# A change to a kernel

A Trainium2 kernel in raw Bass. Each change is traced through the code before it is run; then its result is given, and at the end why.

## The reference

~~~python
import numpy as np
import jax
import jax.numpy as jnp
def _softmax(x, axis=-1):
    return jax.nn.softmax(x, axis=axis)
def _gelu(x):
    return jax.nn.gelu(x, approximate=True)
def _silu(x):
    return jax.nn.silu(x)
def _sigmoid(x):
    return jax.nn.sigmoid(x)
def _layernorm(x, axis=-1, eps=1e-05):
    m = jnp.mean(x, axis=axis, keepdims=True)
    v = jnp.var(x, axis=axis, keepdims=True)
    return (x - m) / jnp.sqrt(v + eps)
def _scatter_add(tgt, idx, src, axis=0):
    return tgt.at[idx].add(src)
def _segment_sum(src, seg, n):
    return jax.ops.segment_sum(src, seg, n)
kernel_name = 'mk_recurrent_d1_jaxref_r8_34bced'
def setup_inputs(seed: int=0):
    np.random.seed(seed)
    _w = jnp.asarray
    def _L0_attn_setup():
        import jax, jax.numpy as jnp
        import numpy as np
        HIDDEN = 256
        KEY = 256
        EPS = 1e-05
        key = jax.random.key(seed)
        k1, k2, k3 = jax.random.split(key, 3)
        B, S = (4, 256)
        x = jax.random.normal(k1, (B, S, HIDDEN), dtype=jnp.float32)
        bq = 1.0 / np.sqrt(HIDDEN)
        qkv = jax.random.uniform(k2, (HIDDEN, KEY * 3), minval=-bq, maxval=bq, dtype=jnp.float32)
        bo = 1.0 / np.sqrt(KEY)
        o_proj = jax.random.uniform(k3, (KEY, HIDDEN), minval=-bo, maxval=bo, dtype=jnp.float32)
        gamma = jnp.ones((HIDDEN,), dtype=jnp.float32)
        beta = jnp.zeros((HIDDEN,), dtype=jnp.float32)
        return {'x': x, 'qkv': qkv, 'o_proj': o_proj, 'gamma': gamma, 'beta': beta}
    _L0_attn_in = _L0_attn_setup()
    def _L0_ffn_setup():
        import jax, jax.numpy as jnp
        import numpy as np
        B, S, H = (2, 64, 256)
        E, I, K = (64, 176, 6)
        NS = 2
        SH_I = I * NS
        key = jax.random.key(seed)
        ks = jax.random.split(key, 6)
        s = 0.02
        return {'hidden_states': jax.random.normal(ks[0], (B, S, H), jnp.float32), 'gate_w': jax.random.normal(ks[1], (E, H), jnp.float32) * s, 'experts_w1': jax.random.normal(ks[2], (E, I, H), jnp.float32) * s, 'experts_w2': jax.random.normal(ks[3], (E, H, I), jnp.float32) * s, 'shared_gate_up': jax.random.normal(ks[4], (2 * SH_I, H), jnp.float32) * s, 'shared_down': jax.random.normal(ks[5], (H, SH_I), jnp.float32) * s}
    _L0_ffn_in = _L0_ffn_setup()
    _d = {'L0_attn_x': _L0_attn_in['x'], 'L0_attn_qkv': _L0_attn_in['qkv'], 'L0_attn_o_proj': _L0_attn_in['o_proj'], 'L0_attn_gamma': _L0_attn_in['gamma'], 'L0_attn_beta': _L0_attn_in['beta'], 'L0_ffn_gate_w': _L0_ffn_in['gate_w'], 'L0_ffn_experts_w1': _L0_ffn_in['experts_w1'], 'L0_ffn_experts_w2': _L0_ffn_in['experts_w2'], 'L0_ffn_shared_gate_up': _L0_ffn_in['shared_gate_up'], 'L0_ffn_shared_down': _L0_ffn_in['shared_down']}
    _x0 = _d['L0_attn_x']
    _d['L0_attn_x'] = jax.random.normal(jax.random.fold_in(jax.random.key(seed), 1), (8, 256, 256), dtype=_x0.dtype)
    del _x0
    return _d
def reference(L0_attn_x, L0_attn_qkv, L0_attn_o_proj, L0_attn_gamma, L0_attn_beta, L0_ffn_gate_w, L0_ffn_experts_w1, L0_ffn_experts_w2, L0_ffn_shared_gate_up, L0_ffn_shared_down):
    def _L0_attn_ref(x, qkv, o_proj, gamma, beta):
        import jax, jax.numpy as jnp
        import numpy as np
        HIDDEN = 256
        KEY = 256
        EPS = 1e-05
        residual = x
        mu = jnp.mean(x, axis=-1, keepdims=True)
        var = jnp.mean((x - mu) ** 2, axis=-1, keepdims=True)
        x_norm = (x - mu) / jnp.sqrt(var + EPS) * gamma + beta
        q = x_norm @ qkv[:, :KEY]
        k = x_norm @ qkv[:, KEY:2 * KEY]
        v = x_norm @ qkv[:, 2 * KEY:]
        scale = 1.0 / jnp.sqrt(jnp.float32(KEY))
        scores = jnp.einsum('bsk,btk->bst', q, k) * scale
        S_len = x.shape[1]
        causal = jnp.tril(jnp.ones((S_len, S_len), dtype=bool))
        scores = jnp.where(causal[None], scores, -jnp.inf)
        attn = jax.nn.softmax(scores, axis=-1)
        out = attn @ v
        out = out @ o_proj
        return out + residual
    def _L0_ffn_ref(hidden_states, gate_w, experts_w1, experts_w2, shared_gate_up, shared_down):
        import jax, jax.numpy as jnp
        import numpy as np
        B, S, H = (2, 64, 256)
        E, I, K = (64, 176, 6)
        NS = 2
        SH_I = I * NS
        orig_shape = hidden_states.shape
        x = hidden_states.reshape(-1, orig_shape[-1])
        router_logits = x @ gate_w.T
        probs = jax.nn.softmax(router_logits, axis=-1)
        topk_w, topk_idx = jax.lax.top_k(probs, K)
        topk_w = topk_w / jnp.sum(topk_w, axis=-1, keepdims=True)
        combine = jnp.sum(jax.nn.one_hot(topk_idx, E, dtype=x.dtype) * topk_w[..., None], axis=1)
        h = jax.nn.silu(jnp.einsum('th,eih->tei', x, experts_w1))
        y = jnp.einsum('tei,ehi->teh', h, experts_w2)
        routed_out = jnp.einsum('teh,te->th', y, combine)
        gu = x @ shared_gate_up.T
        g, u = jnp.split(gu, 2, axis=-1)
        shared_out = jax.nn.silu(g) * u @ shared_down.T
        return (routed_out + shared_out).reshape(orig_shape)
    x = L0_attn_x
    xn = _layernorm(x, axis=-1)
    s = _L0_attn_ref(xn, L0_attn_qkv, L0_attn_o_proj, L0_attn_gamma, L0_attn_beta)
    g = _silu(_L0_ffn_ref(xn, L0_ffn_gate_w, L0_ffn_experts_w1, L0_ffn_experts_w2, L0_ffn_shared_gate_up, L0_ffn_shared_down))
    x = x + s * g
    return x
_drawn_inputs = setup_inputs
def setup_inputs(seed=0):
    import zlib
    import numpy as np
    out = dict(_drawn_inputs(seed))
    spreads = {'L0_attn_gamma': (1.0, 0.6), 'L0_attn_beta': (0.0, 0.8)}
    factors = {'L0_attn_qkv': 8.0,
     'L0_attn_o_proj': 8.0,
     'L0_ffn_gate_w': 6.305,
     'L0_ffn_experts_w1': 5.911,
     'L0_ffn_experts_w2': 5.885,
     'L0_ffn_shared_gate_up': 5.643,
     'L0_ffn_shared_down': 5.642}
    for name, (base, spread) in spreads.items():
        noise = np.random.default_rng([zlib.crc32(name.encode()), seed]).standard_normal(out[name].shape)
        drawn = base * np.exp(spread * noise) if base else spread * noise
        out[name] = jnp.asarray(drawn.astype(out[name].dtype))
    for name, factor in factors.items():
        out[name] = (out[name] * factor).astype(out[name].dtype)
    return out
~~~

## The kernel

This version passes the check below. Parts that the changes do not touch are left out, as marked.

~~~python
from contextlib import ExitStack
import concourse.bass as bass
from concourse import mybir
F32 = mybir.dt.float32
F16 = mybir.dt.float16
BF16 = mybir.dt.bfloat16
I32 = mybir.dt.int32
U32 = mybir.dt.uint32
ALU = mybir.AluOpType
ACT = mybir.ActivationFunctionType
AX_X = mybir.AxisListType.X
P = 128
def gated_moe_attention(nc, x, qkv_t, o_proj, gamma_beta, gate_t, w1_t, w2_main, w2_rest,
                        shared_up_t, shared_down_t, out):
    T, H = x.shape
    E, _, HC, I = w1_t.shape
    NT = T // P
    NB = 8
    S = T // NB
# ... lines 20 to 23 left out
    SI = shared_down_t.shape[0]
    SC = (SI + P - 1) // P
    SW = [min(P, SI - m * P) for m in range(SC)]
    GROUPS, GT = 4, NT // 4
# ... lines 28 to 37 left out
    with ExitStack() as ctx:
        def sb(name, shape, dt=F32):
            return ctx.enter_context(nc.sbuf_tensor(name, [P] + shape, dt))
# ... lines 41 to 44 left out
        bank = [ctx.enter_context(nc.psum_tensor(f"bank{i}", [P, 512], F32)) for i in range(8)]
        ident = sb("ident", [P])
        before = sb("before", [P], BF16)
# ... lines 48 to 59 left out
        select_a = sb("select_a", [RA, RA], F16)
        gb = sb("gb", [2, HC])
# ... lines 62 to 72 stand in the diff
        stats = sb("stats", [GT, 6])
        stats2 = sb("stats2", [NT, 6])
# ... lines 75 to 113 left out
        mean_var2 = sb("mean_var2", [NT, 2])
        rstd2 = sb("rstd2", [NT])
# ... lines 116 to 121 stand in the diff
        idx_sb = [[sb(f"idx_sb{c}{i}", [2], U32) for i in range(2)] for c in range(2)]
        used = {0: 0, 1: 0}
        def room(which, n):
            space = (space_a, space_b)[which]
            start = used[which]
            used[which] = start + n
            assert used[which] <= NT * RA * E // 2
            return space[:, start:start + n]
        y_sb = [room(0, 4 * H).rearrange("p (i s d) -> p i s d", i=2, s=2) for _ in range(2)]
        xg = [[room(0, 2 * H).rearrange("p (s d) -> p s d", s=2) for _ in range(2)] for _ in range(2)]
        hid = [room(0, 3 * P) for _ in range(2)]
        th = [room(0, 3 * P) for _ in range(2)]
        xg_t = [room(0, HC * SLOTS).rearrange("p (c s) -> p c s", c=HC) for _ in range(2)]
        used[0] = 0
        yg = [room(0, 2 * K * H).rearrange("p (s k d) -> p s k d", s=2, k=K) for _ in range(2)]
        z_sb = room(0, 2 * H).rearrange("p (s d) -> p s d", s=2)
        z_t = room(0, HC * S).rearrange("p (c s) -> p c s", c=HC)
        g_t = room(0, HC * S).rearrange("p (c s) -> p c s", c=HC)
        vo = room(1, 2 * H).rearrange("p (s d) -> p s d", s=2)
# ... lines 141 to 149 stand in the diff
        gated = room(1, 2 * H)
        out_sb = [room(1, 2 * H) for _ in range(2)]
# ... lines 152 to 157 left out
        x_in = [sem(f"x_in{g}") for g in range(GROUPS)]
        qkv_in, o_in, gb_in, gate_in, up_in = sem("qkv_in"), sem("o_in"), sem("gb_in"), sem("gate_in"), sem("up_in")
        pool_const, dve_const = sem("pool_const"), sem("dve_const")
        const_ready = sem("const_ready")
        wqk_done, wqk_ready = sem("wqk_done"), sem("wqk_ready")
        ln_step, var_ready, rstd_step, rstd_ready = sem("ln_step"), sem("var_ready"), sem("rstd_step"), sem("rstd_ready")
        xn_ready, xn_stored = sem("xn_ready"), sem("xn_stored")
        xnt_done, xnt_ready = sem("xnt_done"), sem("xnt_ready")
# ... lines 166 to 170 left out
        own_step, spread_ready, spread_done, slots_ready = (sem(n) for n in ("own_step", "spread_ready", "spread_done", "slots_ready"))
# ... lines 172 to 178 left out
        round_stored, extra_clear = sem("round_stored"), sem("extra_clear")
        gathers_begun, stores_begun, hot_a_begun = sem("gathers_begun"), sem("stores_begun"), sem("hot_a_begun")
# ... lines 181 to 187 left out
        gu_done, tg_ready, hg_step, hs_ready = sem("gu_done"), sem("tg_ready"), sem("hg_step"), sem("hs_ready")
        down_done, down_read, routed_step, ffn_th_ready = sem("down_done"), sem("down_read"), sem("routed_step"), sem("ffn_th_ready")
# ... lines 190 to 194 left out
        def rounds(eng, experts, again):
            experts(0)
            eng.wait_ge(most_ready, 1)
            n = eng.value_load(most_int[0:1, 0:1], min_val=1, max_val=T)
            with eng.If(n > SLOTS):
                with eng.Fori(1, ROUNDS) as r:
                    with eng.If(n > r * SLOTS):
                        again(r)
        def batches(body, eng):
            body(0, 0, 0)
            with eng.Fori(0, NB // 2 - 1) as j:
                body(2 * j + 1, 1, j)
                body(2 * j + 2, 0, j)
            body(NB - 1, 1, NB // 2 - 1)
        @block.sync
# ... lines 210 to 215 stand in the diff
                sp.dma_start(w1_sb[c][:], w1_t[bass.ds(2 * p, 2), :, :, :].rearrange("o p c i -> p o c i")).then_inc(w1_in[c], 16)
            def load_w2(p, c, np):
                for i in range(2):
                    sp.wait_ge(y_done[i], np)
                sp.dma_start(w2_sb[c][:], w2_main[bass.ds(2 * p, 2), :, :].rearrange("o p d -> p o d")).then_inc(w2_in[c], 16)
                rest = w2_rest[bass.ds(2 * p, 2), :, :].rearrange("o p d -> p o d")
                sp.dma_start(w2r_sb[c][0:IR, :, 0, :], rest).then_inc(w2_in[c], 16)
                sp.dma_start(w2r_sb[c][64:64 + IR, :, 1, :], rest).then_inc(w2_in[c], 16)
            def store_y(p, c, np):
                for i in range(2):
                    sp.wait_ge(y_ready[i], np)
                rows = y_rows[bass.ds(2 * p * SLOTS, 2 * SLOTS), :].rearrange("(o t p) d -> p o t d", o=2, p=P)
                sp.dma_start(rows, y_sb[c][:]).then_inc(y_stored[c], 16)
            def first_weights(r):
                sp.wait_ge(w2r_clear, 2)
# ... lines 231 to 233 left out
            def experts(r):
# ... lines 235 to 242 left out
                sp.wait_ge(xn_stored, 16 * GROUPS)
                for c in range(2):
                    sp.wait_ge(y_stored[c], 16 * (E // 4) * (r + 1))
                sp.sem_inc(round_stored, 1)
            def again(r):
                first_weights(r)
                sp.wait_ge(extra_done, NT * r)
                sp.sem_inc(stores_begun, 1)
                experts(r)
            for g in range(GROUPS):
# ... lines 253 to 262 stand in the diff
                for i in range(2):
                    sp.wait_ge(out_ready[i], j + 1)
                    sp.dma_start(out_tiles[:, bass.ds(2 * (2 * j + i), 2), :],
                                 out_sb[i].rearrange("p (s d) -> p s d", s=2)).then_inc(out_stored[i], 16)
            for i in range(2):
                sp.wait_ge(out_stored[i], 16 * (NB // 2))
            sp.wait_ge(xn_stored, 16 * GROUPS)
        @block.gpsimd
        def _(pool):
# ... lines 272 to 292 left out
            def rstd_of(g):
                ts = slice(g * GT, (g + 1) * GT)
                pool.wait_ge(var_ready, g + 1)
                pool.tensor_scalar(var_eps[:, ts], mean_var[:, ts, 1], EPS, None, ALU.add).then_inc(rstd_step, 1)
                pool.wait_ge(rstd_step, g + 1)
                pool.tensor_tensor(rstd[:, ts], var_eps[:, ts], minus_half[:, ts], ALU.pow).then_inc(rstd_ready, 1)
            def count_before(g):
                pool.wait_ge(chosen_ready, g + 1)
                for t in range(g * GT, (g + 1) * GT):
                    if t:
                        pool.wait_ge(before_step, t)
                    pool.tensor_tensor(chosen_before[:, t + 1, :], chosen_before[:, t, :], chosen[:, t, :],
                                       ALU.add).then_inc(before_step, 1)
            rstd_of(0)
            rstd_of(1)
# ... lines 308 to 316 stand in the diff
                pool.wait_ge(idx_ready[c][i], n + 1)
                pool.wait_ge(xg_t_done[c][i], n)
                pool.sem_inc(gathers_begun, 1)
                for h in range(2):
                    pool.indirect_dma_start(xg[c][i][:, h, :], None, xn_rows,
                                            bass.IndirectOffsetOnAxis(ap=idx_sb[c][i][:, h:h + 1], axis=0)).then_inc(xg_in[c][i], 16)
            def experts(r):
                pool.wait_ge(xn_stored, 16 * GROUPS)
                pool.wait_ge(slots_ready, r + 1)
                pool.sem_inc(gathers_begun, 1)
# ... lines 327 to 330 left out
            def gather_extra(r):
                with pool.Fori(0, NT) as t:
                    n = r * NT + t
                    pool.wait_ge(extra_in, K * 16 * n)
                    pool.tensor_copy(yi_sb[0][:, 0:1, :], y_row[:, bass.ds(t, 1), :]).then_inc(extra_idx_ready, 1)
# ... lines 336 to 338 left out
                    pool.sem_inc(gathers_begun, 1)
                    for k in range(K):
                        pool.indirect_dma_start(yg[0][:, 0, k, :], None, y_rows,
                                                bass.IndirectOffsetOnAxis(ap=yi_sb[0][:, 0, k:k + 1], axis=0)).then_inc(extra_in, 16)
# ... lines 343 to 347 left out
            pool.tensor_scalar(var_eps[:], mean_var2[:, :, 1], EPS, None, ALU.add).then_inc(rstd2_step, 1)
            pool.tensor_scalar(minus_mean2[:], mean_var2[:, :, 0], -1.0, None, ALU.mult).then_inc(rstd2_step, 1)
# ... lines 350 to 352 left out
            pool.tensor_tensor(shift2[:], minus_mean2[:], rstd2[:], ALU.mult).then_inc(shift2_ready, 1)
            pool.wait_ge(fin_done, 1)
            pool.wait_ge(rounds_done, 1)
            with pool.Fori(0, NB // 2) as j:
                for i in range(2):
                    pool.wait_ge(yg_in[i], 2 * K * 16 * j)
                    pool.tensor_copy(yi_sb[i][:], y_row[:, bass.ds(2 * (2 * j + i), 2), :]).then_inc(yi_ready[i], 1)
                    pool.wait_ge(yi_ready[i], j + 1)
                    pool.wait_ge(combined[i], j)
                    pool.sem_inc(gathers_begun, 1)
                    for s in range(2):
                        for k in range(K):
                            pool.indirect_dma_start(yg[i][:, s, k, :], None, y_rows,
                                                    bass.IndirectOffsetOnAxis(ap=yi_sb[i][:, s, k:k + 1], axis=0)).then_inc(yg_in[i], 16)
# ... lines 367 to 372 left out
        def _(act):
            act.dma_start(gate_sb[:], gate_t).then_inc(gate_in, 16)
# ... lines 375 to 380 stand in the diff
                               hot_b[:, bass.ds(t, 1), :, :, :].rearrange("p o g b e -> p (o g b e)"), ACT.Copy,
                               scale=token_no[:, bass.ds(t, 1)]).then_inc(hot_b_scaled, 1)
            for g in range(GROUPS):
                for u in range(2):
                    act.wait_ge(xnt_done, 2 * g + u + 1)
                    t = g * GT + 2 * u
# ... lines 387 to 399 stand in the diff
                act.copy(xg_t[i][:].rearrange("p c s -> p (c s)"), bank[i][:]).then_inc(xg_t_ready[i], 1)
                act.wait_ge(up_done[i], n + 1)
                act.wait_ge(hid_ready[i], n)
                act.activation(th[i][:], bank[2 + i][:, 0:3 * P], ACT.Tanh, scale=0.5).then_inc(th_ready[i], 1)
            def experts(r):
                with act.Fori(0, E // 4) as j:
# ... lines 406 to 420 left out
            def z_evac(b):
                act.wait_ge(zt_done, b + 1)
                act.wait_ge(scores_done, b)
                for c in range(HC):
                    ins = act.activation(z_t[:, c, :], bank[3][:, c * S:(c + 1) * S], ACT.Identity,
                                         bias=gb[:, 1, c:c + 1], scale=gb[:, 0, c:c + 1])
                ins.then_inc(zt_ready, 1)
            def g_evac(b):
                act.wait_ge(gt_done, b + 1)
                act.copy(g_t.rearrange("p c s -> p (c s)"), bank[1][:]).then_inc(gt_ready, 1)
            def vo_evac(b):
# ... lines 432 to 443 stand in the diff
            def batch(b, i, n):
                first, last = (isinstance(b, int) and b == v for v in (0, NB - 1))
                if not last:
# ... lines 447 to 450 left out
                act.activation(probs[:, 0:P], scores[:, 0:P], ACT.Exp, bias=row_bias[:, 0:1], scale=SCALE,
# ... lines 452 to 462 stand in the diff
                    g_evac(b + 1)
                if not first:
                    ffn_tanh(b - 1, 1 - i, n)
                if not last:
# ... lines 467 to 470 left out
            z_evac(0)
# ... lines 472 to 476 left out
        def _(dve):
# ... lines 478 to 495 left out
            def normalise(g):
                dve.wait_ge(rstd_ready, g + 1)
                for t in range(g * GT, (g + 1) * GT):
                    ins = dve.tensor_scalar(xn_all[:, t, :], x_all[:, t, :], mean_var[:, t, 0:1], rstd[:, t:t + 1],
                                            ALU.subtract, ALU.mult)
                ins.then_inc(xn_ready, 1)
# ... lines 502 to 507 stand in the diff
                ins.then_inc(route_step, 1)
                dve.wait_ge(route_step, rs[0])
            def route(g):
# ... lines 511 to 517 left out
                dve.tensor_scalar(neg_max[:, ts], top8[:, ts, 0], -1.0, None, ALU.mult).then_inc(top_ready, 1)
# ... lines 519 to 523 left out
            def rank(g):
# ... lines 525 to 527 left out
                dve.scalar_tensor_tensor(out=rank_int[:, ts], in0=flat(chosen), scalar=-float(BIG),
                                         in1=bank[4 + g // 2][:, (g % 2) * GT * E:(g % 2 + 1) * GT * E],
                                         op0=ALU.mult, op1=ALU.add).then_inc(rank_step, 1)
# ... lines 531 to 555 left out
            dve.tensor_reduce(same_expert[:], ident[:].rearrange("p (a e) -> p e a", a=RA), AX_X, ALU.add).then_inc(dve_const, 1)
            dve.tensor_reduce(partition_a[:], ident[:].rearrange("p (a e) -> p a e", a=RA), AX_X, ALU.add).then_inc(dve_const, 1)
# ... lines 558 to 572 left out
            rank(1)
            route(2)
# ... lines 575 to 583 stand in the diff
                dve.scalar_tensor_tensor(out=hid[i][:], in0=th[i][:], scalar=1.0, in1=bank[2 + i][:, 0:3 * P],
                                         op0=ALU.add, op1=ALU.mult).then_inc(hid_ready[i], 1)
# ... lines 586 to 589 left out
            def finish(r, t):
                n = 6 * (NT * r + t)
                row = lambda a: a[:, bass.ds(t, 1), :].rearrange("p o e -> p (o e)")
                ranks = rank_int[:, bass.ds(t * E, E)]
                dve.wait_ge(exp_ready, GROUPS)
# ... lines 595 to 601 left out
                dve.scalar_tensor_tensor(out=f_k1[:], in0=row(chosen), scalar=ABOVE, in1=f_slot[:],
                                         op0=ALU.mult, op1=ALU.subtract).then_inc(fin_step, 1)
# ... lines 604 to 616 left out
                dve.tensor_scalar(row(weight)[:, 0:K], f_wk[:, 0:K], f_inv[:, 0:1], 0.5, ALU.mult, ALU.mult).then_inc(fin_step, 1)
            def place_slots(r):
                n = 4 * r
                for h in range(2):
                    dve.wait_ge(hot_a_read, 2 * r + h + 1)
                    dve.tensor_tensor(own[:, h * 512:(h + 1) * 512].rearrange("p (g e) -> p g e", e=EG),
                                      bank[6 + h][:].rearrange("p (g e) -> p g e", e=EG),
                                      same_expert[:].unsqueeze(1).broadcast_to([P, 64, EG]), ALU.mult).then_inc(own_step, 1)
                dve.wait_ge(own_step, n + 2)
                with nc.allow_low_precision(reason="one number below 2048 among zeros"):
                    dve.tensor_reduce(lists[:], own[:].rearrange("p (g e) -> p g e", e=EG), AX_X, ALU.add).then_inc(own_step, 1)
                dve.wait_ge(own_step, n + 3)
                dve.tensor_tensor(spread, lists[:].rearrange("p (g b) -> p g b", g=E // EG).unsqueeze(2).broadcast_to([P, E // EG, RA, RA]),
                                  select_a[:].unsqueeze(1).broadcast_to([P, E // EG, RA, RA]), ALU.mult).then_inc(spread_ready, 1)
                dve.wait_ge(spread_done, r + 1)
                dve.tensor_copy(slot_token[:], bank[6][:, 0:2 * E].rearrange("p (h e) -> p h e", h=2)).then_inc(slots_ready, 1)
# ... lines 633 to 638 stand in the diff
                        y_evac(u, 0, n0 + 2 * t + u, m0 + t)
                        if not (isinstance(t, int) and t == NT - 1 and u == 1):
# ... lines 641 to 643 left out
                def statistics2(t):
                    for u in range(2):
                        ins = dve.bn_stats(stats2[:, bass.ds(2 * t + u, 1), :].rearrange("p o d -> p (o d)"),
                                           xn_all[:, bass.ds(2 * t + u, 1), :].rearrange("p o d -> p (o d)"))
                    ins.then_inc(stats2_step, 1)
                if isinstance(r, int):
# ... lines 650 to 656 left out
                    with dve.Fori(NT // 2, NT - 1) as t:
                        four(t)
                else:
                    with dve.Fori(0, NT - 1) as t:
# ... lines 661 to 666 stand in the diff
                    dve.wait_ge(extra_in, K * 16 * (n + 1))
                    dve.wait_ge(extra_step, K * n)
                    dve.tensor_copy(wk_sb[:, 0:1, 0:K], weight[:, bass.ds(t, 1), 0:K]).then_inc(extra_step, 1)
                    for k in range(K):
                        dve.wait_ge(extra_step, K * n + k + 1)
                        dve.scalar_tensor_tensor(out=total, in0=yg[0][:, 0, k, :], scalar=wk_sb[:, 0, k:k + 1], in1=total,
                                                 op0=ALU.mult, op1=ALU.add).then_inc(extra_step if k < K - 1 else extra_done, 1)
            def again(r):
                add_extra(r - 1)
                dve.tensor_scalar(round_rank_a[:].rearrange("p t e -> p (t e)"), rank_a[:].rearrange("p t e -> p (t e)"),
                                  round_a[:, bass.ds(r, 1)], None, ALU.subtract).then_inc(own_step, 1)
                dve.wait_ge(own_step, 4 * r)
                dve.sem_inc(hot_a_begun, 1)
                with dve.Fori(0, NT) as t:
# ... lines 681 to 684 left out
            dve.wait_ge(extra_clear, 1)
            dve.wait_ge(count_done, 1)
# ... lines 687 to 692 stand in the diff
                dve.wait_ge(scores_done, b + 1)
                dve.wait_ge(probs_ready, b)
                dve.tensor_tensor(scores, bank[3][:, 0:3 * P], causal[:], ALU.add).then_inc(scores_read, 1)
                dve.wait_ge(scores_read, b + 1)
                dve.tensor_reduce(row_max[:, 0:1], scores[:, 0:P], AX_X, ALU.max)
# ... lines 698 to 720 stand in the diff
                for q in rows:
# ... lines 722 to 731 stand in the diff
                for s in range(2):
                    ins = dve.scalar_tensor_tensor(out=att[:, s * H:(s + 1) * H], in0=bank[6][:, s * H:(s + 1) * H],
                                                   scalar=row_inv[:, s:s + 1],
                                                   in1=xn_all[:, bass.ds(2 * b + s, 1), :].rearrange("p o d -> p (o d)"),
                                                   op0=ALU.mult, op1=ALU.add)
# ... lines 737 to 741 left out
            def final(b, i, n):
                dve.wait_ge(ffn_th_ready, b + 1)
                dve.scalar_tensor_tensor(out=gated, in0=ffn_th, scalar=1.0, in1=ffn.rearrange("p s d -> p (s d)"),
                                         op0=ALU.add, op1=ALU.mult).then_inc(final_step, 1)
                dve.wait_ge(pv_read, b + 1)
                dve.wait_ge(final_step, 2 * b + 1)
                dve.tensor_tensor(gated, gated, att, ALU.mult).then_inc(final_step, 1)
                dve.wait_ge(final_step, 2 * b + 2)
                dve.wait_ge(out_stored[i], 16 * n)
                dve.scalar_tensor_tensor(out=out_sb[i], in0=gated, scalar=0.5,
                                         in1=x_all[:, bass.ds(2 * b, 2), :].rearrange("p s d -> p (s d)"),
                                         op0=ALU.mult, op1=ALU.add).then_inc(out_ready[i], 1)
# ... lines 754 to 777 stand in the diff
            attended(NB - 1)
            final(NB - 1, 1, NB // 2 - 1)
        @block.tensor
        def _(pe):
            def product(t, first=False, last=False):
                for g in range(E // EG):
                    ins = pe.matmul(bank[6 + g // 4][:, (g % 4) * P:(g % 4 + 1) * P],
                                    hot_a[:, bass.ds(t, 1), g, :, :].rearrange("p o a e -> p (o a e)"),
                                    hot_b[:, bass.ds(t, 1), g, :, :].rearrange("p o b e -> p (o b e)"),
                                    start=first and g % 4 == 0, stop=last, skip_group_check=True)
                    if last and g % 4 == 3:
                        ins.then_inc(hot_a_read, 1)
            def rank(g):
                dst = bank[4 + g // 2][:, (g % 2) * GT * E:(g % 2 + 1) * GT * E]
# ... lines 792 to 803 left out
            def logits_of(g):
                pe.wait_ge(xn_ready, g + 1)
                for u in range(2):
                    if g:
                        pe.wait_ge(xnt_ready, 2 * (g - 1) + u + 1)
# ... lines 809 to 815 left out
                for i in range(GT):
                    t = g * GT + i
                    pe.wait_ge(xnt_ready, 2 * g + i // 2 + 1)
                    for c in range(HC):
# ... lines 820 to 836 stand in the diff
                for h in range(2):
                    for g in range(E // EG):
# ... lines 839 to 871 left out
            def experts(r):
                n0, m0 = r * (E // 2), r * (E // 4)
                def steps(j, c, last=False):
# ... lines 875 to 877 left out
                    if not last:
                        transpose_x(d, 0, n + 1, m_next)
                    down(c, 0, n, m)
                    if not last:
                        up(d, 0, n + 1, m_next)
                        transpose_x(d, 1, n + 1, m_next)
                    down(c, 1, n, m)
# ... lines 885 to 890 stand in the diff
                steps(E // 4 - 1, 0)
                steps(E // 4 - 1, 1, last=True)
# ... lines 893 to 896 left out
            def again(r):
# ... lines 898 to 900 left out
                with pe.Fori(1, NT - 1) as t:
# ... lines 902 to 906 left out
                product(NT - 1, last=True)
                place_slots(r)
                experts(r)
# ... lines 910 to 930 stand in the diff
                pe.wait_ge(z_ready, b + 1)
                pe.wait_ge(scores_read, b)
                for s in range(2):
                    for c in range(HC):
                        ins = pe.transpose(bank[3][:, c * S + s * P:c * S + (s + 1) * P], z_sb[:, s, c * P:(c + 1) * P], ident[:])
                ins.then_inc(zt_done, 1)
# ... lines 937 to 944 left out
            def vo_of(b):
                pe.wait_ge(vo_ready, b)
                for s in range(2):
                    for k in range(HC):
                        ins = pe.matmul(bank[2][:, s * H:(s + 1) * H], z_t[:, k, s * P:(s + 1) * P], wvo[:, k, :],
                                        start=k == 0, stop=k == HC - 1)
                ins.then_inc(vo_done, 1)
            def scores_of(b):
                pe.wait_ge(gt_ready, b + 1)
                for s in range(2):
                    cols = (slice(0, P), slice(P, 3 * P))[s]
                    for k in range(HC):
# ... lines 957 to 979 stand in the diff
                    ins = pe.transpose(bank[0][:, m * P:(m + 1) * P], probs[:, m * P:(m + 1) * P], ident[:])
                ins.then_inc(pt_done, 1)
                if not last:
# ... lines 983 to 985 left out
                pe.wait_ge(pv_read, b)
# ... lines 987 to 1003 stand in the diff
            scores_of(0)
            batches(batch, pe)
def kernel(L0_attn_x, L0_attn_qkv, L0_attn_o_proj, L0_attn_gamma, L0_attn_beta, L0_ffn_gate_w,
# ... lines 1007 to 1011 left out
    B, S, H = x.shape
    HC = H // P
# ... lines 1014 to 1016 left out
    E, I, _ = w1.shape
# ... lines 1018 to 1038 left out
~~~

## The check

Each version is built for the chip and then run in the instruction-level simulator with its race detector on. The run must end, and the outputs must be finite and agree with the reference within bounds. A version can fail by a data race, a semaphore race, a deadlock, NaN or inf, wrong values, a read of memory that it has not written, or a refusal by the build. The simulator fills memory that was never written with NaN and refuses most reads of bytes that still belong to an earlier tile.

## Change 1, to the kernel above

~~~diff
--- before.py
+++ after.py
@@ -62,11 +62,11 @@
         gate_sb = sb("gate_sb", [HC, E])
         wqk = sb("wqk", [HC, H])
         wvo = sb("wvo", [HC, H])
-        shared_sb = sb("shared_sb", [2 * HC * SI + SC * H])
-        up_sb = shared_sb[:, 0:2 * HC * SI].rearrange("p (c i) -> p c i", c=HC)
-        down_sb = shared_sb[:, 2 * HC * SI:].rearrange("p (m d) -> p m d", m=SC)
-        qkv_sb = shared_sb[:, 0:3 * HC * H].rearrange("p (w c d) -> p w c d", w=3, c=HC)
-        o_sb = shared_sb[:, 3 * HC * H:4 * HC * H].rearrange("p (c d) -> p c d", c=HC)
+        up_sb = sb("up_sb", [HC, 2 * SI])
+        down_sb = sb("down_sb", [SC, H])
+        tg = [sb(f"tg{c}", [S]) for c in range(2)]
+        hg = [sb(f"hg{c}", [S]) for c in range(2)]
+        hs = sb("hs", [SC, S])
         x_all = sb("x_all", [NT, H])
         xn_all = sb("xn_all", [NT, H])
         xn_t = sb("xn_t", [HC, T])
@@ -116,6 +116,8 @@
         minus_mean2 = sb("minus_mean2", [NT])
         shift2 = sb("shift2", [NT])
         extra = sb("extra", [NT, H])
+        qkv_sb = extra[:, 2:2 + 3 * HC, :].rearrange("p (w c) d -> p w c d", w=3)
+        o_sb = extra[:, 2 + 3 * HC:2 + 4 * HC, :]
         w1_sb = [sb(f"w1_sb{c}", [2, HC, I]) for c in range(2)]
         w2_sb = [sb(f"w2_sb{c}", [2, H]) for c in range(2)]
         w2r_sb = [sb(f"w2r_sb{c}", [2, 2, H]) for c in range(2)]
@@ -141,9 +143,6 @@
         scores = room(1, 3 * P)
         probs = room(1, 3 * P)
         probs_t = room(1, 3 * P)
-        tg = [room(1, S) for _ in range(2)]
-        hg = [room(1, S) for _ in range(2)]
-        hs = room(1, SC * S).rearrange("p (m s) -> p m s", m=SC)
         ffn = room(1, 2 * H).rearrange("p (s d) -> p s d", s=2)
         ffn_th = room(1, 2 * H)
         att = room(1, 2 * H)
@@ -210,6 +209,9 @@
         def _(sp):
             for g in range(GROUPS):
                 sp.dma_start(x_all[:, g * GT:(g + 1) * GT, :], x_tiles[:, g * GT:(g + 1) * GT, :]).then_inc(x_in[g], 16)
+            sp.dma_start(up_sb[:], shared_up_t).then_inc(up_in, 16)
+            for m in range(SC):
+                sp.dma_start(down_sb[0:SW[m], m, :], shared_down_t[m * P:m * P + SW[m], :]).then_inc(up_in, 16)
             def load_w1(p, c, np):
                 for i in range(2):
                     sp.wait_ge(up_done[i], np)
@@ -253,10 +255,6 @@
                 sp.wait_ge(xn_ready, g + 1)
                 sp.dma_start(xn_tiles[:, g * GT:(g + 1) * GT, :], xn_all[:, g * GT:(g + 1) * GT, :]).then_inc(xn_stored, 16)
             first_weights(0)
-            sp.wait_ge(wqk_done, 2)
-            sp.dma_start(up_sb, shared_up_t).then_inc(up_in, 16)
-            for m in range(SC):
-                sp.dma_start(down_sb[0:SW[m], m, :], shared_down_t[m * P:m * P + SW[m], :]).then_inc(up_in, 16)
             rounds(sp, experts, again)
             sp.sem_inc(rounds_done, 1)
             with sp.Fori(0, NB // 2) as j:
@@ -308,9 +306,11 @@
             rstd_of(2)
             count_before(0)
             rstd_of(3)
-            for g in range(1, GROUPS):
-                count_before(g)
-            pool.memset(extra[:], 0.0).then_inc(extra_clear, 1)
+            count_before(1)
+            count_before(2)
+            count_before(3)
+            pool.wait_ge(wqk_done, 2)
+            pool.memset(extra[:, 2:NT - 2, :], 0.0).then_inc(extra_clear, 1)
             def gather_x(e, c, i, n):
                 pool.wait_ge(xg_in[c][i], 32 * n)
                 pool.tensor_copy(idx_sb[c][i][:], slot_token[:, :, bass.ds(e, 1)].rearrange("p h o -> p (h o)")).then_inc(idx_ready[c][i], 1)
@@ -375,6 +375,12 @@
             act.dma_start(qkv_sb, qkv_t).then_inc(qkv_in, 16)
             act.dma_start(o_sb, o_proj.rearrange("(c p) n -> p c n", p=P)).then_inc(o_in, 16)
             act.dma_start(gb[:], gamma_beta).then_inc(gb_in, 16)
+            def gate_tanh(v, c, m, src):
+                q = SC * v + m
+                act.wait_ge(gu_done, q + 1)
+                if not isinstance(q, int) or q >= 2:
+                    act.wait_ge(hs_ready, q - 1)
+                act.activation(tg[c][0:SW[m], :], src[0:SW[m], 0:S], ACT.Tanh, scale=0.5).then_inc(tg_ready, 1)
             def scale_b(t, n):
                 act.wait_ge(hot_b_ready, n + 1)
                 act.activation(hot_b[:, bass.ds(t, 1), :, :, :].rearrange("p o g b e -> p (o g b e)"),
@@ -387,13 +393,19 @@
                     act.copy(xn_t[:, :, t * P:(t + 2) * P], bank[u][:].rearrange("p (c s) -> p c s", c=HC)).then_inc(xnt_ready, 1)
                 if g:
                     exps(act, g - 1)
+            for w, dst in enumerate((wqk, wvo)):
+                act.wait_ge(wqk_done, w + 1)
+                act.copy(dst[:].rearrange("p c n -> p (c n)"), bank[w][:]).then_inc(wqk_ready, 1)
             for g in range(GROUPS):
                 for t in range(g * GT, (g + 1) * GT):
                     scale_b(t, t)
+                if g < SC:
+                    gate_tanh(0, g % 2, g, bank[g % 2])
             exps(act, GROUPS - 1)
-            for w, dst in enumerate((wqk, wvo)):
-                act.wait_ge(wqk_done, w + 1)
-                act.copy(dst[:].rearrange("p c n -> p (c n)"), bank[w][:]).then_inc(wqk_ready, 1)
+            act.wait_ge(down_done, 1)
+            act.activation(extra[:, 0:2, :].rearrange("p s d -> p (s d)"), bank[1][:], ACT.Copy, scale=0.5).then_inc(down_read, 1)
+            for m in range(SC):
+                gate_tanh(1, (SC + m) % 2, m, bank[7 - m % 2])
             def expert(c, i, n, m):
                 act.wait_ge(xg_t_done[c][i], m + 1)
                 act.wait_ge(up_done[i], n)
@@ -432,12 +444,6 @@
                 act.wait_ge(vo_done, b + 1)
                 act.wait_ge(pv_done, b)
                 act.copy(vo.rearrange("p s d -> p (s d)"), bank[2][:]).then_inc(vo_ready, 1)
-            def gate_tanh(b, i, m):
-                c = (SC * i + m) % 2
-                act.wait_ge(gu_done, SC * b + m + 1)
-                if not (isinstance(b, int) and b == 0 and m < 2):
-                    act.wait_ge(hs_ready, SC * b + m - 1)
-                act.activation(tg[c][0:SW[m], :], bank[4 + c][0:SW[m], 0:S], ACT.Tanh, scale=0.5).then_inc(tg_ready, 1)
             def ffn_tanh(b, i, n):
                 act.wait_ge(combined[i], n + 1)
                 act.activation(ffn_th, ffn.rearrange("p s d -> p (s d)"), ACT.Tanh, scale=0.5).then_inc(ffn_th_ready, 1)
@@ -452,11 +458,13 @@
                                accum_out=row_sum[:, 0:1])
                 act.activation(probs[:, P:3 * P], scores[:, P:3 * P], ACT.Exp, bias=row_bias[:, 1:2], scale=SCALE,
                                accum_out=row_sum[:, 1:2]).then_inc(probs_ready, 1)
-                gate_tanh(b, i, 0)
-                gate_tanh(b, i, 1)
-                if not last:
-                    z_evac(b + 1)
-                gate_tanh(b, i, 2)
+                shared = not (first or last)
+                for m in range(SC):
+                    c = (SC * (1 - i) + m) % 2
+                    if m == SC - 1 and not last:
+                        z_evac(b + 1)
+                    if shared:
+                        gate_tanh(b + 1, c, m, bank[4 + c])
                 act.wait_ge(pt_done, b + 1)
                 act.copy(probs_t, bank[0][:, 0:3 * P]).then_inc(pt_ready, 1)
                 if not last:
@@ -502,6 +510,16 @@
             def by_group(ranks, t):
                 return (ranks[:, bass.ds(t, 1), :].rearrange("p o (g e) -> p (o g) e", e=EG).unsqueeze(2)
                         .broadcast_to([P, E // EG, RA, EG]))
+            def shared_hidden(v, c, m, src):
+                q, w = SC * v + m, SW[m]
+                dve.wait_ge(tg_ready, q + 1)
+                if not isinstance(q, int) or q >= 2:
+                    dve.wait_ge(hs_ready, q - 1)
+                dve.scalar_tensor_tensor(out=hg[c][0:w, :], in0=tg[c][0:w, :], scalar=1.0, in1=src[0:w, 0:S],
+                                         op0=ALU.add, op1=ALU.mult).then_inc(hg_step, 1)
+                dve.wait_ge(hg_step, q + 1)
+                dve.wait_ge(down_done, v)
+                dve.tensor_tensor(hs[0:w, m, :], hg[c][0:w, :], src[0:w, S:2 * S], ALU.mult).then_inc(hs_ready, 1)
             rs = [0]
             def step(ins):
                 rs[0] += 1
@@ -575,9 +593,12 @@
             one_hots(1)
             rank(2)
             route(3)
+            shared_hidden(0, 0, 0, bank[0])
             one_hots(2)
             rank(3)
+            shared_hidden(0, 1, 1, bank[1])
             one_hots(3)
+            shared_hidden(0, 0, 2, bank[0])
             def hidden(i, n):
                 dve.wait_ge(th_ready[i], n + 1)
                 dve.wait_ge(y_done[i], n)
@@ -633,6 +654,9 @@
             def experts(r):
                 n0, m0 = r * (E // 2), r * (E // 4)
                 hidden(0, n0)
+                if isinstance(r, int):
+                    dve.wait_ge(down_done, 2)
+                    dve.tensor_scalar(extra[:, NT - 2:NT, :].rearrange("p s d -> p (s d)"), bank[6][:], 0.5, None, ALU.mult).then_inc(down_read, 1)
                 def four(t):
                     for u in range(2):
                         hidden(1, n0 + 2 * t + u)
@@ -661,6 +685,8 @@
                         four(t)
                 four(NT - 1)
             def add_extra(r):
+                dve.wait_ge(down_read, 2)
+                dve.sem_inc(hot_a_begun, 1)
                 with dve.Fori(0, NT) as t:
                     total = extra[:, bass.ds(t, 1), :].rearrange("p o d -> p (o d)")
                     n = r * NT + t
@@ -687,6 +713,8 @@
             dve.tensor_reduce(most[:], bank[2][:, 0:E], AX_X, ALU.max).then_inc(count_read, 1)
             dve.wait_ge(count_read, 1)
             dve.tensor_copy(most_int[:], most[:]).then_inc(most_ready, 1)
+            for m in range(SC):
+                shared_hidden(1, (SC + m) % 2, m, bank[7 - m % 2])
             rounds(dve, experts, again)
             dve.memset(wk_sb[:], 0.0).then_inc(fin_done, 1)
             def softmax_head(b):
@@ -698,23 +726,16 @@
                 dve.tensor_reduce(row_max[:, 1:2], scores[:, P:3 * P], AX_X, ALU.max).then_inc(max_ready, 1)
                 dve.wait_ge(max_ready, b + 1)
                 dve.tensor_scalar(row_bias[:], row_max[:], -SCALE, None, ALU.mult).then_inc(bias_ready, 1)
-            def shared_hidden(b, i, m):
-                c, w = (SC * i + m) % 2, SW[m]
-                dve.wait_ge(tg_ready, SC * b + m + 1)
-                if not isinstance(b, int) or SC * b + m >= 2:
-                    dve.wait_ge(hs_ready, SC * b + m - 1)
-                dve.scalar_tensor_tensor(out=hg[c][0:w, :], in0=tg[c][0:w, :], scalar=1.0, in1=bank[4 + c][0:w, 0:S],
-                                         op0=ALU.add, op1=ALU.mult).then_inc(hg_step, 1)
-                dve.wait_ge(hg_step, SC * b + m + 1)
-                dve.wait_ge(down_done, b)
-                dve.tensor_tensor(hs[0:w, m, :], hg[c][0:w, :], bank[4 + c][0:w, S:2 * S], ALU.mult).then_inc(hs_ready, 1)
+            def in_extra(b):
+                return isinstance(b, int) and b in (0, NB - 1)
             def add_shared(b):
-                dve.wait_ge(down_done, b + 1)
                 dve.wait_ge(ffn_th_ready, b)
                 dve.wait_ge(final_step, 2 * b)
-                dve.scalar_tensor_tensor(out=ffn.rearrange("p s d -> p (s d)"), in0=bank[7][:], scalar=0.5,
-                                         in1=extra[:, bass.ds(2 * b, 2), :].rearrange("p s d -> p (s d)"),
-                                         op0=ALU.mult, op1=ALU.add).then_inc(down_read, 1)
+                if not in_extra(b):
+                    dve.wait_ge(down_done, b + 2)
+                    dve.scalar_tensor_tensor(out=ffn.rearrange("p s d -> p (s d)"), in0=bank[7][:], scalar=0.5,
+                                             in1=extra[:, bass.ds(2 * b, 2), :].rearrange("p s d -> p (s d)"),
+                                             op0=ALU.mult, op1=ALU.add).then_inc(down_read, 1)
                 dve.tensor_copy(wk_sb[:, :, 0:K], weight[:, bass.ds(2 * b, 2), 0:K]).then_inc(routed_step, 1)
             def combine(b, i, n, rows):
                 before = 2 * K * b
@@ -722,10 +743,12 @@
                     k, s = q // 2, q % 2
                     if q == 0:
                         dve.wait_ge(yg_in[i], 2 * K * 16 * (n + 1))
-                        dve.wait_ge(down_read, b + 1)
+                        if not in_extra(b):
+                            dve.wait_ge(down_read, b + 2)
                     dve.wait_ge(routed_step, before + max(q, 1))
                     dve.scalar_tensor_tensor(out=ffn[:, s, :], in0=yg[i][:, s, k, :], scalar=wk_sb[:, s, k:k + 1],
-                                             in1=ffn[:, s, :], op0=ALU.mult, op1=ALU.add
+                                             in1=extra[:, 2 * b + s, :] if in_extra(b) and q < 2 else ffn[:, s, :],
+                                             op0=ALU.mult, op1=ALU.add
                                              ).then_inc(combined[i] if q == 2 * K - 1 else routed_step, 1)
             def attended(b):
                 dve.wait_ge(pv_done, b + 1)
@@ -754,24 +777,29 @@
             def batch(b, i, n):
                 first = isinstance(b, int) and b == 0
                 pb, pi = b - 1, 1 - i
+                def hidden_here(m):
+                    if not in_extra(b):
+                        c = (SC * (1 - i) + m) % 2
+                        shared_hidden(b + 1, c, m, bank[4 + c])
                 softmax_head(b)
                 if not first:
                     add_shared(pb)
                     combine(pb, pi, n, range(0, 2))
-                shared_hidden(b, i, 0)
+                hidden_here(0)
                 if not first:
                     attended(pb)
                     combine(pb, pi, n, range(2, 4))
-                shared_hidden(b, i, 1)
+                hidden_here(1)
                 if not first:
                     combine(pb, pi, n, range(4, 8))
-                shared_hidden(b, i, 2)
+                hidden_here(2)
                 if not first:
                     combine(pb, pi, n, range(8, 2 * K))
                 inverse(b)
                 dve.wait_ge(inv_ready, b + 1)
                 if not first:
                     final(pb, pi, n)
+            dve.wait_ge(down_read, 2)
             batches(batch, dve)
             add_shared(NB - 1)
             combine(NB - 1, 1, NB // 2 - 1, range(2 * K))
@@ -820,17 +848,54 @@
                         ins = pe.matmul(bank[2 + g % 2][:, i * E:(i + 1) * E], xn_t[:, c, t * P:(t + 1) * P],
                                         gate_sb[:, c, :], start=c == 0, stop=c == HC - 1)
                 ins.then_inc(logits_done, 1)
+            def weights_product(w):
+                left_w = qkv_sb[:, (0, 2)[w], :, :]
+                right_w = (qkv_sb[:, 1, :, :], o_sb)[w]
+                for m in range(HC):
+                    for k in range(HC):
+                        ins = pe.matmul(bank[w][:, m * H:(m + 1) * H], left_w[:, k, m * P:(m + 1) * P],
+                                        right_w[:, k, :], start=k == 0, stop=k == HC - 1)
+                ins.then_inc(wqk_done, 1)
+            def gate_up(v, c, m, dst):
+                q = SC * v + m
+                b = {0: 0, 1: NB - 1}[v] if isinstance(v, int) else v - 1
+                if not isinstance(q, int) or q >= 2:
+                    pe.wait_ge(hs_ready, q - 1)
+                for part in range(2):
+                    for k in range(HC):
+                        ins = pe.matmul(dst[0:SW[m], part * S:(part + 1) * S],
+                                        up_sb[:, k, part * SI + m * P:part * SI + m * P + SW[m]],
+                                        xn_t[:, k, bass.ds(b * S, S)], start=k == 0, stop=k == HC - 1)
+                ins.then_inc(gu_done, 1)
+            def shared_down(v, dst):
+                pe.wait_ge(hs_ready, SC * (v + 1))
+                pe.wait_ge(down_read, v)
+                for s in range(2):
+                    for m in range(SC):
+                        ins = pe.matmul(dst[:, s * H:(s + 1) * H], hs[0:SW[m], m, s * P:(s + 1) * P],
+                                        down_sb[0:SW[m], m, :], start=m == 0, stop=m == SC - 1)
+                ins.then_inc(down_done, 1)
             logits_of(0)
             logits_of(1)
             rank(0)
             logits_of(2)
             rank(1)
             logits_of(3)
+            pe.wait_ge(qkv_in, 16)
+            pe.wait_ge(o_in, 16)
+            pe.wait_ge(xnt_ready, 2 * GROUPS)
+            weights_product(0)
+            weights_product(1)
             products(0)
             rank(2)
+            pe.wait_ge(up_in, 16 * (1 + SC))
+            pe.wait_ge(wqk_ready, 2)
+            gate_up(0, 0, 0, bank[0])
             products(1)
             rank(3)
+            gate_up(0, 1, 1, bank[1])
             products(2)
+            gate_up(0, 0, 2, bank[0])
             products(3)
             def place_slots(r):
                 pe.wait_ge(spread_ready, r + 1)
@@ -885,6 +950,8 @@
                 transpose_x(0, 0, n0, m0)
                 up(0, 0, n0, m0)
                 transpose_x(0, 1, n0, m0)
+                if isinstance(r, int):
+                    shared_down(1, bank[6])
                 with pe.Fori(0, E // 4 - 1) as j:
                     steps(j, 0)
                     steps(j, 1)
@@ -910,21 +977,13 @@
             pe.wait_ge(before_step, NT)
             pe.wait_ge(logits_ready, GROUPS)
             pe.matmul(bank[2][:, 0:E], ones[:], chosen_before[:, NT, :], start=True, stop=True).then_inc(count_done, 1)
-            pe.wait_ge(qkv_in, 16)
-            pe.wait_ge(o_in, 16)
-            pe.wait_ge(xnt_ready, 2 * GROUPS)
-            def weights_product(w):
-                left_w = qkv_sb[:, (0, 2)[w], :, :]
-                right_w = (qkv_sb[:, 1, :, :], o_sb)[w]
-                for m in range(HC):
-                    for k in range(HC):
-                        ins = pe.matmul(bank[w][:, m * H:(m + 1) * H], left_w[:, k, m * P:(m + 1) * P],
-                                        right_w[:, k, :], start=k == 0, stop=k == HC - 1)
-                ins.then_inc(wqk_done, 1)
-            weights_product(0)
+            shared_down(0, bank[1])
             place_slots(0)
-            weights_product(1)
-            pe.wait_ge(wqk_ready, 2)
+            gate_up(1, 1, 0, bank[7])
+            pe.wait_ge(slots_ready, 1)
+            gate_up(1, 0, 1, bank[6])
+            gate_up(1, 1, 2, bank[7])
+            pe.wait_ge(down_read, 1)
             pe.wait_ge(count_read, 1)
             rounds(pe, experts, again)
             def transpose_z(b):
@@ -957,23 +1016,15 @@
                         ins = pe.matmul(bank[3][:, cols], g_t[:, k, s * P:(s + 1) * P], z_t[:, k, 0:(s + 1) * P],
                                         start=k == 0, stop=k == HC - 1)
                 ins.then_inc(scores_done, 1)
-            def gate_up(b, i, m):
-                c = (SC * i + m) % 2
-                if not (isinstance(b, int) and b == 0 and m < 2):
-                    pe.wait_ge(hs_ready, SC * b + m - 1)
-                for part in range(2):
-                    for k in range(HC):
-                        ins = pe.matmul(bank[4 + c][0:SW[m], part * S:(part + 1) * S],
-                                        up_sb[:, k, part * SI + m * P:part * SI + m * P + SW[m]],
-                                        xn_t[:, k, bass.ds(b * S, S)], start=k == 0, stop=k == HC - 1)
-                ins.then_inc(gu_done, 1)
             def batch(b, i, n):
                 last = isinstance(b, int) and b == NB - 1
-                gate_up(b, i, 0)
-                gate_up(b, i, 1)
-                if not last:
-                    transpose_z(b + 1)
-                gate_up(b, i, 2)
+                shared = not isinstance(b, int)
+                for m in range(SC):
+                    c = (SC * (1 - i) + m) % 2
+                    if m == SC - 1 and not last:
+                        transpose_z(b + 1)
+                    if shared:
+                        gate_up(b + 1, c, m, bank[4 + c])
                 pe.wait_ge(probs_ready, b + 1)
                 pe.wait_ge(pt_ready, b)
                 for m in range(3):
@@ -987,17 +1038,11 @@
                 pe.matmul(bank[6][:, 0:H], probs_t[:, 0:P], vo[:, 0, :], start=True, stop=True)
                 pe.matmul(bank[6][:, H:2 * H], probs_t[:, P:2 * P], vo[:, 0, :], start=True, stop=False)
                 pe.matmul(bank[6][:, H:2 * H], probs_t[:, 2 * P:3 * P], vo[:, 1, :], start=False, stop=True).then_inc(pv_done, 1)
-                pe.wait_ge(hs_ready, SC * (b + 1))
-                pe.wait_ge(down_read, b)
-                for s in range(2):
-                    for m in range(SC):
-                        ins = pe.matmul(bank[7][:, s * H:(s + 1) * H], hs[0:SW[m], m, s * P:(s + 1) * P],
-                                        down_sb[0:SW[m], m, :], start=m == 0, stop=m == SC - 1)
-                ins.then_inc(down_done, 1)
+                if shared:
+                    shared_down(b + 1, bank[7])
                 if not last:
                     vo_of(b + 1)
                     scores_of(b + 1)
-            pe.wait_ge(up_in, 16 * (1 + SC))
             transpose_z(0)
             g_of(0)
             vo_of(0)
~~~

### Trace

1. Hunks in order.
 - Allocation: `shared_sb` goes. `up_sb`, `down_sb`, `tg`, `hg`, `hs` become own tensors, and `qkv_sb`/`o_sb` become views of `extra` rows 2..9.
 - `room(1, …)` loses `tg`, `hg`, `hs`.
 - SP: the up/down loads move to the start, and the `wqk_done` wait goes.
 - Pool: the memset covers `extra[:, 2:NT-2]` after `wqk_done` 2.
 - ACT: `gate_tanh` takes (v, c, m, src). Copies of wqk/wvo come earlier. v=0 and v=1 run before the experts, and an ACT write fills `extra[:, 0:2]`.
 - ACT batch: tanh only for batches 1..6, as v=b+1.
 - DVE: `shared_hidden` is re-indexed, `extra[:, 14:16]` is written from bank 6, and `add_extra` gains a wait and an increment.
 - DVE: `in_extra`, `add_shared`, `combine` and `batch` change.
 - PE: `weights_product`, `gate_up` and `shared_down` move and are re-indexed. Banks 0, 1, 6, 7 serve v=0,1; 4, 5, 7 serve the rest.

2. Sizes: NT=16, H=256, HC=2, SI=352, SC=3, SW=[128,128,96], NB=8, S=256. `up_sb` + `down_sb` is 1408+768=2176 floats, as much as `shared_sb` had. `tg`, `hg`, `hs` add 512+512+768=1792 floats, or 7168 B per partition. Other tensors are left out, so no total can be formed.

3. Does the alias of `extra` lose weights? `qkv_sb` is rows 2..7 and `o_sb` rows 8..9. The memset of rows 2..13 follows `pool.wait_ge(wqk_done, 2)`, and the second increment sits on the last matmul reading both. Rows 0..1 and 14..15 are outside the weights. Rows 0..1 are written by ACT in full (512 columns of bank 1), rows 14..15 by DVE. No gap.

4. Banks 0 and 1 early: `weights_product` follows `xnt_ready` 8, so the transposes have been evacuated. `gate_up(0,0,0,bank[0])` follows `wqk_ready` 2. q=2 reuses bank 0 after `hs_ready` 1. `shared_down(0, bank[1])` waits `hs_ready` 3, so q=1 has been read. The expert phase follows `pe.wait_ge(down_read, 1)`, so ACT has read bank 1. Clean.

5. Banks 6 and 7 for v=1: q=3 goes to bank 7 after `place_slots(0)`, whose `spread_ready` wait follows the DVE reads. q=4 goes to bank 6 after `slots_ready` 1, the evacuation of bank 6. q=5 returns to bank 7 after `hs_ready` 4. ACT and DVE use `7 - m % 2`: 7, 6, 7; c is 1, 0, 1 on both. `shared_down(1, bank[6])` waits `hs_ready` 6. Consistent.

6. Can the interleaving lock up? DVE `shared_hidden(0,0,0)` needs `tg_ready` 1: ACT after group 0's scaling and `gu_done` 1, so PE past `products(0)` and `rank(2)`. DVE has issued the one-hots of groups 0 and 1 and routes through 3 by then. For m=1 PE must pass `rank(3)`, fed by `route(3)`; for m=2, `products(2)`, fed by `one_hots(2)`. Both are earlier in DVE order. `shared_hidden(1, …)` waits `down_done` 1, from PE before `place_slots(0)`. No cycle in the printed lines.

7. `down_read` has two incrementers, ACT then DVE. DVE's follows `down_done` 2, and `shared_down(1)` itself waits `down_read` 1. Ordered.

8. Indices in the batch phase: `batches` runs body(0,0,0), then three trips of (2j+1, 1, j), (2j+2, 0, j), then body(7,1,3). PE and ACT run the shared part for b=1..6 with v=2..7. For b=1, i=1: c=m%2 and q=6+m, equal parity. For b=2, i=0: c=(3+m)%2 and q=9+m, equal parity. DVE's `hidden_here` matches. Final `down_done` is 2+6=8, what `add_shared(6)` asks for (`b + 2`). No shortage.

9. Which call adds the shared part of batch 0? DVE `batch(0, 0, 0)` has `first` true and calls neither `add_shared` nor `combine`. The next call is `body(2 * j + 1, 1, j)` inside `Fori`, with j a runtime value, and `pb = b - 1`. On trip j=0, pb has the value 0 but is an expression. `in_extra` reads `isinstance(b, int) and b in (0, NB - 1)`, so it returns False. PE's own `shared = not isinstance(b, int)` depends on the same property of loop values: were they ints, no batch in the loop would get its shared part at all.

10. Consequence for pb=0: `add_shared` takes the general branch. `dve.wait_ge(down_done, b + 2)` is 2, already met. It computes `ffn = 0.5*bank[7] + extra[:, 0:2]`. `extra[:, 0:2]` already holds half of batch 0's shared output from ACT, so bank 7 is an extra term. Batch 0's product was put in bank 1, never in bank 7. The last printed write to bank 7 is `gate_up(1, 1, 2, bank[7])`, gate and up columns of batch 7; partitions 96..127 keep those of m=0. Left-out expert code may overwrite the bank, but nothing there is batch 0's output and no printed line zeroes it.

11. Is bank 7 perhaps being written by PE at that moment? In batch 1 `shared_down(2, bank[7])` waits `hs_ready` 9, supplied by `hidden_here(2)`, which DVE issues after `add_shared(0)`. So the read is ordered before the overwrite. It sees old, finite data, not NaN, because bank 7 was fully written.

12. Counts after that surplus increment: `down_read` is 3 after pb=0, where the scheme expected 2. `combine(0)` waits only 2, so that wait no longer covers the `ffn` write. `routed_step` 1 comes from the tensor copy behind it on DVE, as the passing `row_max` pair also relies on a later instruction's increment. From pb=1 the read of bank 7 still precedes the hidden steps that let PE write v=b+1 again. Surplus increments cannot starve a wait. Whether the detector accepts these orderings is a secondary doubt.

13. Last batch: `add_shared(7)` and `combine(7, …)` come from the plain call with `NB - 1`, so `in_extra` is true. q<2 takes `extra[:, 14 + s, :]`, written under `down_done` 2. Right. Only value 0 is missed.

14. Size of the error: gate columns have spread about 0.02·5.643·16 ≈ 1.8, so half adds about 0.9 to many `ffn` entries of batch 0 before the silu. The product with attention carries it into `out` for 256 rows.

15. Weighing: the misrouted batch 0 is certain on every schedule and gives finite, wrong rows. The `down_read` surplus is a possible ordering complaint, but other chains appear to cover it. Space cannot be summed. The forecast is wrong values, from `in_extra(pb)` never being true for batch 0.

Verdict before the run: it gives wrong values (chance of passing: 4 in 100).

### Result

The version gave wrong values.

~~~text
output 0 (8, 256, 256): relative error 6.991e-02 (under 2e-2 is asked for); farthest at (0, 218, 185): -117.46553039550781 for -417.4787902832031
~~~

## Trying a fix

Steps 9 and 10 found this fault: the farthest element, (0, 218, 185), -117.47 for -417.48, lies in batch 0, whose `pb` is a loop value. DVE must reach `pb` 0 as a Python int; peeling its first trip supplies that for `add_shared` and `combine` together.

~~~diff
--- before.py
+++ after.py
@@ -801,5 +801,11 @@
                     final(pb, pi, n)
             dve.wait_ge(down_read, 2)
-            batches(batch, dve)
+            batch(0, 0, 0)
+            batch(1, 1, 0)
+            batch(2, 0, 0)
+            with dve.Fori(1, NB // 2 - 1) as j:
+                batch(2 * j + 1, 1, j)
+                batch(2 * j + 2, 0, j)
+            batch(NB - 1, 1, NB // 2 - 1)
             add_shared(NB - 1)
             combine(NB - 1, 1, NB // 2 - 1, range(2 * K))
~~~

`batch(1, 1, 0)` makes `in_extra(0)` true, so bank 7 is skipped and `extra[:, 0:2]` enters `combine` once. `down_read` stays 2 until batch 1 raises it to 3, the count that `combine(1)` awaits, and ends at 8. Batches 1 and 2 keep their order and slots; `hidden_here` still serves both. Left-out helpers must accept these integers, as they do 0 and 7. A second value error in later batches could be hidden, but the printed indices agree. Chance of passing: 90 in 100.

The patched version passed the check.

The run confirms that taking batches 1 and 2 out of DVE's loop brings the outputs within bounds; it does not test those rows alone, and the patched version was not run on a chip. The raise of `down_read` to 3 comes from `add_shared(1)`, which the call `batch(2, 0, 0)` makes; `batch(1, 1, 0)` leaves the count at 2. The patch cures the fault, adds no wait and gives up no overlap or part of the change. Its cost is a DVE copy of the schedule in `batches`. Peeling inside `batches` would also serve, but PE's `shared = not isinstance(b, int)` and the lookup in `gate_up` would then have to change.

## Why change 1 failed

The rule comes from the code: a Python test on a loop value is decided once, when the kernel is built, so it cannot pick out a trip. Before the change nothing depended on it here: every batch's shared product went to bank 7, and `add_shared` read bank 7 for every `b`. A chip would run the same instructions and add the same unrelated bank 7 contents, so it would be harmed too (not run).

The trace in hindsight. Step 9 decided it, and step 10 drew the arithmetic. The recounted numbers hold: 2176 and 1792 floats, `hs_ready` 9, `down_done` 8, three loop trips. One phrase is false: step 10 says that `extra[:, 0:2]` holds half of batch 0's shared output. It holds the whole, because `hg` is `(tanh(g/2) + 1) * g`, twice the silu, so bank 1 holds twice the output and `scale=0.5` restores it; the conclusion stands. The size in step 14 and the content of bank 7 in step 10 rest on left-out expert code. Step 10's last printed write to bank 7 also holds only where no further round runs: in such a round the printed `again` calls `product`, which writes banks 6 and 7. That product is not batch 0's shared output either. Step 12's doubt about the surplus `down_read` increment drew no message in the failing run; the patched version lacks it, because pb=0 skips that branch. The space total that step 2 left open did not stop the build.

To carry over. Where edge iterations take a different path by an `isinstance(b, int)` test in a software-pipelined loop, check also the delayed index `b - 1`: the edge batch's second half may run inside the loop. Then either peel enough iterations or give that batch the same path as the others.
